# A change to a kernel

A Trainium2 kernel in raw Bass. Each change is traced through the code before it is run; then its result is given, and at the end why.

## The inputs

The reference program's inputs, by name, type and shape:

~~~text
L0_attn_x: float32 [4, 512, 256]
L0_attn_Wx: float32 [512, 256]
L0_attn_Wz: float32 [512, 256]
L0_attn_WB: float32 [8192, 256]
L0_attn_WC: float32 [8192, 256]
L0_attn_Wdt: float32 [64, 256]
L0_attn_Wlam: float32 [64, 256]
L0_attn_Wth: float32 [4096, 256]
L0_attn_A_log: float32 [64]
L0_attn_Bn_w: float32 [128]
L0_attn_Cn_w: float32 [128]
L0_attn_B_bias: float32 [64, 128]
L0_attn_C_bias: float32 [64, 128]
L0_attn_Wout: float32 [256, 512]
L0_ffn_Wr: float32 [64, 256]
L0_ffn_Wg: float32 [64, 256, 96]
L0_ffn_Wu: float32 [64, 256, 96]
L0_ffn_Wd: float32 [64, 96, 256]
~~~

## The kernel

This version passes the check below. Parts that the changes do not touch are left out, as marked.

~~~python
from contextlib import ExitStack, nullcontext
import numpy as np
import concourse.bass as bass
from concourse import mybir
F32 = mybir.dt.float32
F32R = mybir.dt.float32r
I32, U32 = mybir.dt.int32, mybir.dt.uint32
ALU = mybir.AluOpType
ACT = mybir.ActivationFunctionType
AX_X = mybir.AxisListType.X
P = 128
BATCH, SEQ, D = 4, 512, 256
SG = 2
KD = D // P
NE, NI, TOPK = 64, 96, 8
# ... lines 16 to 25 stand in the diff
NC = SEQ // CL
DIN = NH * HP
KI = DIN // P
UN = 4
# ... lines 30 to 36 left out
class Signal:
    def __init__(self, every, ctx, nc, name, ahead=0, unit=1):
        self.sem, self.first, self.unit = ctx.enter_context(nc.semaphore(name)), 1 + ahead, unit
        every.append(self)
    def at(self, n):
        return n * self.unit + self.first
def split_matmul(e, dst, pairs, start, stop):
    n, c, ins = len(pairs) * 3, 0, None
    for (ah, al), (mh, ml) in pairs:
        for a, m in ((ah, mh), (al, mh), (ah, ml)):
            ins = e.matmul(dst, a, m, start=start and c == 0, stop=stop and c == n - 1,
# ... lines 48 to 50 left out
def build(nc, x_in, w_gu, w_down, w_router, w_att, w_x, w_z, w_dtl, w_dth, a_log, w_out, bias_in, norm_w_in,
          rank_in, ident_in, cst_in, out):
    with ExitStack() as ctx:
        signals = []
        def ev(name, ahead=0):
            return Signal(signals, ctx, nc, name, ahead)
# ... lines 57 to 62 left out
        bank = [ctx.enter_context(nc.psum_tensor(f"bank{i}", [P, SEQ], F32)) for i in range(8)]
        sb = sb_in(ctx)
# ... lines 65 to 72 left out
        wr_sb = sb("wr_sb", [P, KD, NE])
# ... lines 74 to 79 left out
        cst = sb("cst", [P, at_col])
        constant = lambda n: cst[:, CST[n][0]:CST[n][0] + CST[n][1]]
        one_hot = constant("one_hot")
        before, every = sb("before", [P, P], F32R), sb("every", [P, P], F32R)
# ... lines 84 to 90 stand in the diff
            sb = sb_in(ffn_ctx)
            wgu = sb("wgu", [P, NE, KD, NI2])
# ... lines 93 to 99 stand in the diff
            rank_raw = xt[1][:, :, :].rearrange("p t d -> p (t d)")[:, 0:2 * P + 2]
            xg = [xh[:, :, :].bitcast(F32).rearrange("p k (b d) -> p (k b) d", d=D), xl[:, :, :].bitcast(F32).rearrange("p k (b d) -> p (k b) d", d=D),
                  sb("xg2", [P, 4, D])]
            slot, nth, fourth = (sb(n, [P, RT * TOPK]) for n in ("slot", "nth", "fourth"))
            wd = [sb(f"wd{i}", [NI, D]) for i in range(NWD)]
# ... lines 105 to 107 left out
            ys = [sb(f"ys{i}", [P, 4, D]) for i in range(NYS)]
            acc = [sb(f"acc{i}", [P, D]) for i in range(2)]
            with ExitStack() as route_ctx:
                sb = sb_in(route_ctx)
                xn1, xc1, sq1 = (sb(n, [P, KD, SEQ]) for n in ("xn1", "xc1", "sq1"))
# ... lines 113 to 119 stand in the diff
        xbc = [sb(f"xbc{i}", [P, 4, SEQ]) for i in range(4)]
        rot = [sb(f"rot{i}", [P, 4, SEQ]) for i in range(2)]
        tmp = sb("tmp", [P, 4, SEQ])
        cs_sn = [sb(f"cs_sn{i}", [P, 2, SEQ]) for i in range(2)]
# ... lines 124 to 139 left out
        wb_raw, th_raw = keep[:, 0:4, :].rearrange("p t d -> p (t d)"), sb("th_raw", [P, D])
        acc4, ykq = keep[:, 4:8, :], sb("ykq", [P, D])
        stage = [ykq, th_raw]
# ... lines 143 to 172 left out
        row_dram = nc.dram_tensor("row_dram", [NP, 2, ROWW], F32, kind="Internal").ap()
        rr_dram = [nc.dram_tensor(f"rr_dram{i}", [8, SEQ], F32, kind="Internal").ap() for i in range(2)]
        a_const, a_x = arr("a_const"), arr("a_x")
        a_wgu, a_out = arr("a_wgu"), arr("a_out")
        a_zf, a_sc = [arr(f"a_zf{i}") for i in range(NH2)], soft("a_sc")
        a_sp = [soft(f"a_sp{i}") for i in range(2)]
        a_xg, a_wd, a_ys = ([arr(f"{n}{i}") for i in range(c)] for n, c in (("a_xg", NXG), ("a_wd", NWD), ("a_ys", NYS)))
        a_yk = [soft(f"a_yk{i}") for i in range(TOPK)]
# ... lines 181 to 183 left out
        e_lg, e_sub, e_ex, e_chain, e_mask, e_rank, e_tc, e_row = (
            ev(n) for n in "e_lg e_sub e_ex e_chain e_mask e_rank e_tc e_row".split())
        e_idx, e_owner, e_w8, e_xtT, e_xt = (ev(n) for n in "e_idx e_owner e_w8 e_xtT e_xt".split())
        e_xgT, e_xe, e_gu, e_sl, e_hh, e_hTm, e_hT, e_dn, e_ys = (
# ... lines 188 to 201 left out
        def layernorm_pe(e, r, streams):
# ... lines 203 to 213 left out
            for r, x, xc, sq, xn, h, l, std, rstd, mb, vb in runs:
                e.wait_ge(e_rstd.sem, e_rstd.at(r + 1))
                for t in range(TT):
                    ins = e.matmul(mb[:, t * P:(t + 1) * P], rstd[:, t:t + 1].to_broadcast([P, P]), ident[:, :], start=True, stop=True)
                ins.then_inc(e_rb.sem, 1)
        def layernorm_dve(e, r, streams, b=None):
            runs = [(r + i, x) + LN_TILES[i] for i, x in enumerate(streams)]
            for r, x, xc, sq, xn, h, l, std, rstd, mb, vb in runs:
                e.wait_ge(e_mean.sem, e_mean.at(r + 1))
                for k in range(KD):
                    ins = e.tensor_tensor(xc[:, k, :], x(k), mb[:, :], ALU.subtract)
# ... lines 225 to 228 left out
            for r, x, xc, sq, xn, h, l, std, rstd, mb, vb in runs:
                e.wait_ge(e_rb.sem, e_rb.at(r + 1))
                for k in range(KD):
                    e.tensor_tensor(xn[:, k, 0:SEQ], xc[:, k, :], mb[:, :], ALU.mult).then_inc(e_xn.sem, 1)
            for r, x, xc, sq, xn, h, l, std, rstd, mb, vb in runs if b is not None else ():
                for k in range(KD):
                    e.wait_ge(e_xh.sem, e_xh.at(KD * b + k + 1))
                    e.tensor_tensor(l[:, k, :], xn[:, k, 0:SEQ], h[:, k, :].bitcast(F32), ALU.subtract).then_inc(e_xl.sem, 1)
        def layernorm_act(e, r, streams, b=None):
# ... lines 238 to 242 left out
                e.wait_ge(e_var.sem, e_var.at(r + 1))
                e.activation(std[:, :], vb[:, 0:TT], ACT.Sqrt, bias=eps_ln[:, 0:1]).then_inc(e_std.sem, 1)
            for r, x, xc, sq, xn, h, l, std, rstd, mb, vb in runs if b is not None else ():
# ... lines 246 to 252 stand in the diff
        xTb, gub, hTb, dnb, aTb = bank[0:2], bank[2:4], bank[4], bank[5:7], bank[7]
        half_streams = lambda h: [stream(h * SG + s) for s in range(SG)]
        per_half = lambda a, h, n: a[:, h * n:h * n + n] if isinstance(h, int) else a[:, bass.ds(h * n, n)]
        def route_pe(e, g, h, r):
            e.wait_ge(e_xt.sem, e_xt.at(4 * g))
            e.wait_ge(e_owner.sem, e_owner.at(g))
            layernorm_pe(e, r, half_streams(h))
            for s in range(SG):
                x = (xn, xn1)[s]
                e.wait_ge(e_xn.sem, e_xn.at(KD * (r + s + 1)))
                for t in range(TT):
                    for k in range(KD):
                        ins = e.matmul(lgb[:, (s * TT + t) * NE:(s * TT + t + 1) * NE], x[:, k, t * P:(t + 1) * P], wr_sb[:, k, :],
# ... lines 266 to 276 left out
            for t in range(RT - 1):
                n = RT - 1 - t
                e.matmul(rkb[:, (t + 1) * NE:].rearrange("p (t n) -> p t n", n=NE), every[:, :],
                         chosen[:, t, :].unsqueeze(1).to_broadcast([P, n, NE]), start=False, stop=t == RT - 2, skip_group_check=True)
            for t in range(RT):
                ins = e.matmul(cntb, every[:, :], chosen[:, t, :], start=t == 0, stop=t == RT - 1)
            ins.then_inc(e_rank.sem, 1)
            e.wait_ge(e_tc.sem, e_tc.at(g + 1))
            e.transpose(rowb, ecol[:, 0:1], ident[:, :]).then_inc(e_row.sem, 1)
        def route_act(e, g, h, r):
            layernorm_act(e, r, half_streams(h))
            e.wait_ge(e_sub.sem, e_sub.at(g + 1))
            e.activation(ex[:, :, :], lg[:, :, :], ACT.Exp).then_inc(e_ex.sem, 1)
            for p in range(4):
                e.wait_ge(e_xtT.sem, e_xtT.at(4 * g + p + 1))
                e.activation(xt[h][:, 2 * p:2 * p + 2, :].rearrange("p t d -> p (t d)"), xtb[p][:, :], ACT.Copy).then_inc(e_xt.sem, 1)
# ... lines 293 to 299 stand in the diff
                slots = slot8[:, :, k:k + 1].to_broadcast([P, RT, NE])
                ins = e.tensor_tensor(ex[:, :, :], lg[:, :, :], slots, ALU.is_equal)
            elif i % 3 == 1:
                ins = e.scalar_tensor_tensor(ex[:, :, :], ex[:, :, :], 0.5, comb[:, :, :], ALU.mult, ALU.mult)
            else:
                ins = e.tensor_reduce(per_half(w8, h, RT)[:, :, k], ex[:, :, :], AX_X, ALU.add)
            ins.then_inc(e_mt.sem, 1)
            e.wait_ge(e_mt.sem, e_mt.at(g * 3 * TOPK + i + 1))
        def route_dve(e, g, h, r):
            n = [0]
            def step(ins, alone=False):
                ins.then_inc(e_chain.sem, 1)
                n[0] += 1
                e.wait_ge(e_chain.sem, e_chain.at(g * CHAIN + n[0]))
                if alone:
                    e.nop(nofuse=True)
            layernorm_dve(e, r, half_streams(h))
            logits = lgb[:, 0:RT * NE].rearrange("p (t n) -> p t n", t=RT)
            wide = lambda a: a[:, :].unsqueeze(2).to_broadcast([P, RT, NE])
            per_expert = lambda a: a[:, :].unsqueeze(1).to_broadcast([P, RT, NE])
            e.wait_ge(e_lg.sem, e_lg.at(SG * (g + 1)))
            step(e.tensor_reduce(lmax[:, :], logits, AX_X, ALU.max))
            e.tensor_tensor(lg[:, :, :], logits, wide(lmax), ALU.subtract).then_inc(e_sub.sem, 1)
            e.wait_ge(e_ex.sem, e_ex.at(g + 1))
            e.nop(nofuse=True)
            for t in range(RT):
                ins = e.max(top[:, t, :], ex[:, t, :])
            step(ins, True)
            for t in range(RT):
                ins = e.match_replace(rest[:, t, :], top[:, t, :], ex[:, t, :], -1.0)
            step(ins)
            e.tensor_scalar(chosen[:, :, :], rest[:, :, :], 0.0, None, ALU.is_lt).then_inc(e_mask.sem, 1)
            step(e.scalar_tensor_tensor(comb[:, :, :], rest[:, :, :], 0.0, ex[:, :, :], ALU.is_lt, ALU.mult))
            step(e.tensor_reduce(wsum[:, :], comb[:, :, :], AX_X, ALU.add))
            step(e.reciprocal(wrec[:, :], wsum[:, :]))
# ... lines 335 to 348 stand in the diff
            step(ins)
            step(e.tensor_scalar(slot[:, :], slot8[:, :, :].rearrange("p t k -> p (t k)"), -1.0, None, ALU.add))
            for part, rows in ((nth, P), (fourth, 4 * P)):
                step(e.tensor_scalar(part[:, :], slot[:, :], 1.0 / rows, -0.5 + 0.5 / rows, ALU.mult, ALU.add))
                step(e.tensor_scalar(part[:, :], part[:, :], MAGIC, None, ALU.add))
                step(e.tensor_scalar(part[:, :], part[:, :], -MAGIC, None, ALU.add))
            step(e.tensor_scalar(fourth[:, :], fourth[:, :], 4.0 * P - 4.0, None, ALU.mult))
# ... lines 356 to 362 stand in the diff
                    owner_dve(e, g, h)
            if h == 1:
                owner_dve(e, g, h)
            e.nop(nofuse=True).then_inc(e_w8.sem, 1)
            assert n[0] <= CHAIN
            for _ in range(CHAIN - n[0]):
                e.sem_inc(e_chain.sem, 1)
        GI = {0: 0, 2: 1, 3: 2}
        def scattered(e, h, c):
            if h == 1:
                e.wait_ge(a_sc.sem, a_sc.at(RT * TOPK * (c + 1)))
            for i in range(2 if h == 0 else 0):
                e.wait_ge(a_sp[i].sem, a_sp[i].at(RT * TOPK // 2 * (c + 1)))
        def scatter_pool(e, g, t):
            h = g % NH2
# ... lines 378 to 399 stand in the diff
            e.wait_ge(a_yk[k].sem, a_yk[k].at(u + 1))
            if k == 0:
                if u >= 2:
                    e.wait_ge(e_aT.sem, e_aT.at(u - 1))
                e.tensor_scalar(acc[u % 2][:, :], yk[:, k, :], w, None, ALU.mult).then_inc(e_cm.sem, 1)
            else:
                e.wait_ge(e_cm.sem, e_cm.at(u * TOPK + k))
                e.scalar_tensor_tensor(acc[u % 2][:, :], yk[:, k, :], w, acc[u % 2][:, :], ALU.mult, ALU.add).then_inc(e_cm.sem, 1)
        def token_pe(e, g, t):
            u = GI[g] * RT + t
            e.wait_ge(e_cm.sem, e_cm.at((u + 1) * TOPK))
            e.wait_ge(e_xo.sem, e_xo.at(u))
            for m in range(KD):
                ins = e.transpose(aTb[:, m * P:(m + 1) * P], acc[u % 2][:, m * P:(m + 1) * P], ident[:, :])
            ins.then_inc(e_aT.sem, 1)
        def token_dve(e, g, t):
# ... lines 416 to 426 stand in the diff
                if n % 4 == 0:
                    e.wait_ge(a_xg[f % NXG].sem, a_xg[f % NXG].at(f // NXG + 1))
                if B + n >= 2:
                    e.wait_ge(e_xe.sem, e_xe.at(B + n - 1))
                for k in range(KD):
                    ins = e.transpose(xTb[n % 2][:, k * P:(k + 1) * P], xg[f % NXG][:, n % 4, k * P:(k + 1) * P], ident[:, :])
                ins.then_inc(e_xgT.sem, 1)
            def gate_up(n, v):
                e.wait_ge(e_xe.sem, e_xe.at(B + n + 1))
# ... lines 436 to 442 stand in the diff
                e.wait_ge(e_hh.sem, e_hh.at(B + n + 1))
                e.wait_ge(e_hT.sem, e_hT.at(B + n))
                e.transpose(hTb[0:NI, 0:P], hh[n % 2][:, :], ident[:, :]).then_inc(e_hTm.sem, 1)
            def down(n):
                e.wait_ge(e_hT.sem, e_hT.at(B + n + 1))
                e.wait_ge(a_wd[n % NWD].sem, a_wd[n % NWD].at((B + n) // NWD + 1))
# ... lines 449 to 454 stand in the diff
            v = owners(0)
            x_in_feature_rows(0)
            for n in range(LB + 2):
                if n + 1 < LB:
                    x_in_feature_rows(n + 1)
                if n < LB:
                    gate_up(n, v[n % 4])
                if 0 <= n - 1 < LB:
                    h_in_rows(n - 1)
                if n >= 2:
# ... lines 465 to 473 stand in the diff
                e.wait_ge(e_xgT.sem, e_xgT.at(B + n + 1))
# ... lines 475 to 488 stand in the diff
                e.wait_ge(e_sl.sem, e_sl.at(B + n + 1))
                if B + n >= 2:
                    e.wait_ge(e_hTm.sem, e_hTm.at(B + n - 1))
                e.tensor_tensor(hh[n % 2][:, :], sg[n % 2][:, :], gub[n % 2][:, NI:NI2], ALU.mult).then_inc(e_hh.sem, 1)
            def hidden_rows(n):
                e.wait_ge(e_hTm.sem, e_hTm.at(B + n + 1))
# ... lines 495 to 546 stand in the diff
            load_down(1, v[1])
            if c == 0:
                e.wait_ge(e_w8.sem, e_w8.at(NH2))
            load_x(0)
            load_x(1)
            for n in range(LB + 4):
                if n + 2 < LB:
# ... lines 554 to 558 left out
                if n % 4 == 0 and n + 8 < LB:
                    load_x(n // 4 + 2)
        def ffn_pe(e, c, r):
# ... lines 562 to 564 left out
            for t in range(RT if c else 0):
                token_pe(e, NH2 * c + 1, t)
# ... lines 567 to 570 left out
        def ffn_dve(e, c, r):
# ... lines 572 to 574 left out
            for t in range(RT if c else 0):
                for k in range(TOPK):
                    combine_dve(e, NH2 * c + 1, t, k)
                token_dve(e, NH2 * c + 1, t)
        def ffn_pool(e, c):
            for t in range(RT if c == 0 else 0):
                scatter_pool(e, NH2 * c, t)
            for t in range(RT):
                scatter_pool(e, NH2 * c + 1, t)
            for t in range(RT):
                gather_pool(e, NH2 * c, t)
            for t in range(RT if c else 0):
# ... lines 587 to 593 stand in the diff
                e.dma_start(wgu[:, n], w_gu[:, n]).then_inc(a_wgu.sem, 16)
            if c == 0:
                zero_fill_sp(e, 1, 1)
            blocks_sp(e, c)
        e_gc, e_ic, e_az, e_tk, e_xst = (ev(n) for n in "e_gc e_ic e_az e_tk e_xst".split())
        a_gk = soft("a_gk")
        gathers = lambda b: isinstance(b, int)
        def index_pool(e, n, q, j, first):
            c = bass.ds(first + q, 1) if not isinstance(first + q, int) else slice(first + q, first + q + 1)
            e.tensor_copy(ic[j % 2][:, :], idx[:, c]).then_inc(e_ic.sem, 1)
            e.wait_ge(e_ic.sem, e_ic.at(n + 1))
            e.nop(nofuse=True)
        def gather_turn_pool(e, b, n, q, j):
# ... lines 607 to 613 stand in the diff
            c = RT * TOPK + b * NP + q
            w = w[:, c:c + 1] if isinstance(c, int) else w[:, bass.ds(c, 1)]
            acc = acc4[:, tile, :].rearrange("p a d -> p (a d)")
            e.wait_ge(e_az.sem, e_az.at(b + 1))
            e.wait_ge(a_gk.sem, a_gk.at(n + 1))
            e.nop(nofuse=True)
            e.scalar_tensor_tensor(acc, ykq[:, :], w, acc, ALU.mult, ALU.add).then_inc(e_gc.sem, 1)
# ... lines 621 to 627 left out
        def tokens_dve(e, b):
            e.wait_ge(e_tk.sem, e_tk.at(b + 1))
            for i in range(2):
                x = xs[:, SG + b, :, i * 2 * P:(i + 1) * 2 * P].rearrange("p m (t c) -> p m t c", t=2)
                e.tensor_tensor(x, x, bank[6 + i][:, :].rearrange("p (t m c) -> p m t c", t=2, m=KD), ALU.add)
        def stage_act(e, b, n, q, it, j):
            tile = (b - SG) * TT + (it >> 1)
            e.wait_ge(a_sp[j % 2].sem, a_sp[j % 2].at(RT * TOPK // 2 + (b - SG) * (NP // 2) + it * 2 + j // 2))
            e.nop(nofuse=True)
            e.activation(stage[j % 2][:, :], keep[:, bass.ds(tile, 1), :].rearrange("p a d -> p (a d)"), ACT.Copy).then_inc(e_xst.sem, 1)
        def scatter_turn_pool(e, b, n, q, it, j):
            e.wait_ge(a_sp[j % 2].sem, a_sp[j % 2].at(RT * TOPK // 2 + (b - SG) * (NP // 2) + it * 2 + j // 2))
            e.nop(nofuse=True)
# ... lines 641 to 653 stand in the diff
        a_wb, a_th = [arr(f"a_wb{i}") for i in range(2)], [arr(f"a_th{i}") for i in range(2)]
        a_aw, a_tw = arr("a_aw"), arr("a_tw")
        a_wbr, a_thr = arr("a_wbr"), arr("a_thr")
        a_wst, a_tst = [arr(f"a_wst{i}") for i in range(2)], [arr(f"a_tst{i}") for i in range(2)]
        e_wbh, e_wbs, e_thh, e_ths = (ev(n) for n in "e_wbh e_wbs e_thh e_ths".split())
        is_first = lambda b: isinstance(b, int) and b == 0
        pair_of = lambda a, q: a[q] if isinstance(q, int) else a[bass.ds(q, 1)].rearrange(
            "a p w -> (a p) w" if len(a.shape) == 3 else "a p h w -> (a p) h w")
        e_th, e_tu, e_cum = ev("e_th", 1), ev("e_tu"), ev("e_cum")
        e_rnd, e_nfr, e_afr, e_cs = ev("e_rnd"), ev("e_nfr"), ev("e_afr"), ev("e_cs")
        e_xb, e_xcc = ev("e_xb"), ev("e_xcc", 2)
        e_t, e_R, e_D, e_xw, e_xp = ev("e_t", 6), ev("e_R"), ev("e_D"), ev("e_xw"), ev("e_xp")
        e_G, e_M, e_bte, e_bt = ev("e_G"), ev("e_M", 1), ev("e_bte"), ev("e_bt", 4)
        e_S, e_sm, e_H, e_Y, e_yev = ev("e_S", 1), ev("e_sm"), ev("e_H", 2), ev("e_Y", 3), ev("e_yev")
        e_pj, e_X, e_sqs, e_ssm, e_sr = ev("e_pj", 4), ev("e_X", 2), ev("e_sqs", 2), ev("e_ssm", 2), ev("e_sr")
        e_rl, e_p1, e_p2, e_p3, e_p4, e_p5, e_pc = (ev(n) for n in "e_rl e_p1 e_p2 e_p3 e_p4 e_p5 e_pc".split())
        e_z, e_sz, e_yT, e_gt, e_o = (ev(n) for n in "e_z e_sz e_yT e_gt e_o".split())
        W = [bank[4], bank[5], bank[6], bank[7]]
# ... lines 672 to 708 left out
        def prep_act(e, b):
# ... lines 710 to 727 left out
            e.activation(neg_a[:, :], neg_a[:, :], ACT.Copy, scale=-1.0).then_inc(e_pc.sem, 1)
# ... lines 729 to 738 left out
            src = W[2][CL:P, :].rearrange("p (k a q) -> p k q a", k=NC, a=2)
            e.activation(decay_t[CL:P, :, :, :], src, ACT.Copy).then_inc(e_p3.sem, 1)
# ... lines 741 to 747 left out
        def prep_dve(e, b):
            n = [0]
            def step(ins):
                ins.then_inc(e_pd.sem, 1)
                n[0] += 1
                e.wait_ge(e_pd.sem, e_pd.at(b * PREP_STEPS + n[0]))
# ... lines 754 to 771 left out
            e.scalar_tensor_tensor(dth, W[0][0:NH, :], 0.0, sp_l[0:NH, 0, :], ALU.max, ALU.add).then_inc(e_p6.sem, 1)
# ... lines 773 to 786 left out
            e.tensor_copy(end_rows[:, :, 1:NC], ends.unsqueeze(1).to_broadcast([NH, 32, NC - 1])).then_inc(e_p4.sem, 1)
# ... lines 788 to 798 left out
            for t in range(TT):
                e.wait_ge(e_p2.sem, e_p2.at(TT * b + t + 1))
                src = xbanks[t][:, :].rearrange("p (n d) -> p n d", n=NH)
# ... lines 802 to 829 left out
        def wb_high_act(e, q, j, stored):
# ... lines 831 to 837 left out
            e.activation(wb[j % 2][:, 0, :], wb_raw[:, :], ACT.Copy).then_inc(e_wbh.sem, 1)
        def wb_low_dve(e, q, j):
            e.wait_ge(e_wbh.sem, e_wbh.at(q + 1))
            e.tensor_tensor(wb[j % 2][:, 1, :], wb_raw[:, :], wb[j % 2][:, 0, :].bitcast(F32), ALU.subtract).then_inc(e_wbs.sem, 1)
        def th_high_act(e, q, j, stored):
# ... lines 843 to 849 left out
            e.activation(th[j % 2][:, 0, :], th_raw[:, :], ACT.Copy).then_inc(e_thh.sem, 1)
        def th_low_dve(e, q, j):
            e.wait_ge(e_thh.sem, e_thh.at(q + 1))
            e.tensor_tensor(th[j % 2][:, 1, :], th_raw[:, :], th[j % 2][:, 0, :].bitcast(F32), ALU.subtract).then_inc(e_ths.sem, 1)
        def attn_load_sp(e, b):
            wb_load_sp(e, b, 0, 0)
            th_load_sp(e, b, 0, 0)
            for dst, src in ((wx_sb, w_x), (wdtl_sb, w_dtl), (wdth_sb, w_dth),
                             (bias, bias_in), (norm_w, norm_w_in), (neg_a, a_log)):
                e.dma_start(dst[:], src).then_inc(a_aw.sem, 16)
# ... lines 860 to 876 left out
        def prep_sp(e, b):
            e.wait_ge(e_p4.sem, e_p4.at(b + 1))
            e.nop(nofuse=True)
            for a in range(2):
# ... lines 881 to 883 left out
                for kp in range(2):
                    dst = row_dram[:, kp, SEQ + a * (SEQ // 2):SEQ + (a + 1) * (SEQ // 2)]
                    s4 = hrow[r, SEQ:2 * SEQ].rearrange("p (t k c) -> p t k c", t=TT, k=2)
                    e.dma_start(dst.rearrange("q (t c) -> q t c", t=TT), s4[:, :, kp, :]).then_inc(a_roww.sem, 16)
# ... lines 888 to 893 left out
        def row_sp(e, dst, q, cols, sem):
            for a in range(2):
                src = row_dram[q] if isinstance(q, int) else row_dram[bass.ds(q, 1)].rearrange("a r w -> (a r) w")
                half = slice(CL * a, CL * a + CL)
                e.dma_start(dst[half, :], src[a:a + 1, cols].to_broadcast([CL, cols.stop - cols.start])).then_inc(sem, 16)
# ... lines 899 to 912 left out
        def T_dve1(e, m, j, cnt):
            e.wait_ge(e_th.sem, e_th.at(m + 1))
            e.wait_ge(a_dt[j % 2].sem, a_dt[j % 2].at(2 * cnt))
            e.scalar_tensor_tensor(W[2][:, :], W[2][:, :], float(1 / (2 * np.pi)), dt_bc[j % 2][:, :], ALU.mult, ALU.mult).then_inc(e_tu.sem, 1)
            e.wait_ge(e_tu.sem, e_tu.at(m + 1))
            e.wait_ge(e_nfr.sem, e_nfr.at(m))
            e.tensor_tensor_scan(cum[:, :], ones, W[2][:, :], 0.0, ALU.mult, ALU.add).then_inc(e_cum.sem, 1)
        def T_dve2(e, m, j):
# ... lines 921 to 923 left out
            e.scalar_tensor_tensor(nfr[:, :], W[2][:, :], MAGIC, cum[:, :], ALU.subtract, ALU.subtract).then_inc(e_nfr.sem, 1)
# ... lines 925 to 947 left out
        def ss_pe(e, m, j):
            if j % 2 == 0:
                e.wait_ge(e_sr.sem, e_sr.at(m // 2 if isinstance(m, int) else m >> 1))
# ... lines 951 to 966 left out
        def A_dve(e, m, types):
            for ty in types:
                e.wait_ge(e_X.sem, e_X.at(4 * m + 2 * ty + 2))
                e.wait_ge(e_ssm.sem, e_ssm.at(2 * (m - 1) + ty + 1))
                e.tensor_tensor(sqs[:, ty, :], XBANK[1][:, :], sqt[:, ty, :], ALU.add).then_inc(e_sqs.sem, 1)
# ... lines 972 to 980 left out
        def R_sp(e, gm, par, cnt):
# ... lines 982 to 993 left out
            for a in range(2):
                src = rr_dram[par].rearrange("(g a) t -> a g t", a=2)[a:a + 1]
                e.dma_start(rr_bc[par][CL * a:CL * a + CL, :, :], src.to_broadcast([CL, 4, SEQ])).then_inc(a_rr[par].sem, 16)
        def F_dve1(e, n, j, cnt):
# ... lines 998 to 1001 left out
            for ty, dst in ((0, e_xb), (1, e_xcc)):
                r = rr_bc[par][:, (j % 2) * 2 + ty, :]
                both = xbc[j][:, 2 * ty:2 * ty + 2, :]
                e.tensor_tensor(both, both, r.unsqueeze(1).to_broadcast([P, 2, SEQ]), ALU.mult).then_inc(dst.sem, 1)
        def F_dve2(e, n, j, cnt):
# ... lines 1007 to 1009 left out
            e.tensor_tensor_scan(dk, constant("shift_mask"), al_bc[j % 2][:, :], 0.0, ALU.add, ALU.mult).then_inc(e_D.sem, 1)
# ... lines 1011 to 1014 left out
            e.scalar_tensor_tensor(xwp[p2][:, :].rearrange("p (c w) -> p c w", w=PW), dend, constant("last_row"),
                                             x1p[j][:, :].rearrange("p (c w) -> p c w", w=PW), ALU.add, ALU.mult).then_inc(e_xw.sem, 1)
        def F_dve3(e, n, j, q, types):
# ... lines 1018 to 1022 left out
            X, R = xbc[j], rot[j % 2]
# ... lines 1024 to 1038 left out
        def own_pool(e, n, q):
# ... lines 1040 to 1043 left out
            e.tensor_tensor(blocks(own), constant("diag_mask").unsqueeze(1).to_broadcast([P, 2 * TT, CL]), r.unsqueeze(2).to_broadcast([P, 2 * TT, CL]), ALU.mult).then_inc(e_own.sem, 1)
        def D_pool(e, n, j):
            e.wait_ge(e_own.sem, e_own.at(n + 1))
            e.wait_ge(e_xw.sem, e_xw.at(n + 1))
            e.tensor_tensor(dks[j % 2], dks[j % 2], own, ALU.add).then_inc(e_Dp.sem, 1)
# ... lines 1049 to 1057 left out
        def K1_pe(e, p, j, with_F, with_T):
# ... lines 1059 to 1062 left out
            for a in range(2):
                dst, h = W[3 if a == 0 else 0], slice(CL * a, CL * a + CL)
# ... lines 1065 to 1077 left out
        def K_act(e, p, j):
            for eo in range(2):
                e.wait_ge(e_bte.sem, e_bte.at(2 * p + eo + 1))
                e.wait_ge(e_S.sem, e_S.at(p))
                e.activation(btr[:, eo, :], W[1 + eo][:, :], ACT.Copy).then_inc(e_bt.sem, 1)
# ... lines 1083 to 1104 left out
        def K_dve2(e, p, j, cnt):
# ... lines 1106 to 1108 left out
            e.tensor_tensor(v(st_in), v(W[3][:, 0:256]),
                                      constant("head_mask").unsqueeze(2).unsqueeze(3).to_broadcast([P, 4, HP, NC - 1]), ALU.mult).then_inc(e_sm.sem, 1)
            e.wait_ge(e_sm.sem, e_sm.at(p + 1))
            e.wait_ge(a_end[j % 4].sem, a_end[j % 4].at(2 * cnt))
            e.tensor_tensor_scan(st[:, :], end_bc[j % 4][:, :], st_in, 0.0, ALU.mult, ALU.add).then_inc(e_H.sem, 1)
# ... lines 1114 to 1131 left out
        def Y_dve(e, p, q4, n, nfr_done):
# ... lines 1133 to 1139 left out
            e.tensor_tensor(y4(ytmp), y4(YB[CL:P, :]), dec, ALU.mult).then_inc(e_ym.sem, 1)
# ... lines 1141 to 1415 left out
        def tail_dve(e, b, s):
            e.wait_ge(e_Y.sem, e_Y.at((b + 1) * NP))
            for f in range(KI):
                e.wait_ge(e_sz.sem, e_sz.at(KI * b + f + 1))
                e.wait_ge(e_yT.sem, e_yT.at(KI * b + f + 1))
                e.tensor_tensor(gated[:, f, :], silu_z[f], bank[f][:, :], ALU.mult).then_inc(e_gt.sem, 1)
# ... lines 1422 to 1431 left out
        def start_signals(e, n):
            for v in signals[n::5]:
                if v.first:
                    e.sem_inc(v.sem, v.first)
# ... lines 1436 to 1458 left out
        def _(e):
# ... lines 1460 to 1463 left out
            e.activation(col[:, :], rank_raw[:, 2 * P:], ACT.Copy).then_inc(e_init.sem, 1)
# ... lines 1465 to 1498 left out
        def _(e):
            start_signals(e, 3)
            e.memset(xg[2][:, :, :], 0.0)
# ... lines 1502 to 1515 left out
                    end_phase(e, b + 1 + scan // SG)
            ffn_dve(e, 1, LNF + BATCH)
            end_phase(e, BATCH + 2)
# ... lines 1519 to 1525 stand in the diff
            e.dma_start(cst[:, :], cst_in).then_inc(a_const.sem, 16)
            for s in range(BATCH):
                e.dma_start(xs[:, s], seq_of(x_in, s)).then_inc(a_x.sem, 16)
# ... lines 1529 to 1549 left out
def arrays_of(a):
# ... lines 1551 to 1554 left out
    def tiles(w, eo):
        w = w.reshape(NP, 2, -1, eo, D).transpose(0, 3, 4, 1, 2).reshape(NP, eo, KD, P, P)
# ... lines 1557 to 1602 left out
~~~

## The check

Each version is built for the chip and then run in the instruction-level simulator with its race detector on. The run must end, and the outputs must be finite and agree with the reference within bounds. A version can fail by a data race, a semaphore race, a deadlock, NaN or inf, wrong values, a read of memory that it has not written, or a refusal by the build. The simulator fills memory that was never written with NaN and refuses most reads of bytes that still belong to an earlier tile.

## Change 1, to the kernel above

~~~diff
--- before.py
+++ after.py
@@ -16,10 +16,11 @@
 TT = SEQ // P
 RT = SG * TT
 NH2 = BATCH // SG
-NBK = 2 * NE
+NRB = 2 * NE
+LB = NRB + NE
 NXG, NWD, NYS = 3, 4, 3
 NI2 = 2 * NI
-SLOTS = NBK * P
+SLOTS = LB * P
 NH, HP, NS = 64, 8, 128
 NP = NH // 2
 CL = 64
@@ -84,7 +85,10 @@
         col = sb("col", [P, 2])
         idx = sb("idx", [P, NH2 * RT * TOPK], U32)
         w8 = sb("w8", [P, NH2 * RT, TOPK])
-        owner = sb("owner", [1, NH2 * NBK], I32)
+        owner = sb("owner", [1, NRB], I32)
+        need = sb("need", [1, NE // 4], I32)
+        rest0 = sb("rest0", [P, NE])
+        full0, own0 = sb("full0", [P, 1]), sb("own0", [P, 1])
         keep = sb("keep", [P, RT, D])
         ic = [sb(f"ic{i}", [P, 1], U32) for i in range(2)]
         with ExitStack() as ffn_ctx:
@@ -93,7 +97,9 @@
             std1, rstd1 = sb("std1", [P, TT]), sb("rstd1", [P, TT])
             lmax, wsum, wrec = sb("lmax", [P, RT]), sb("wsum", [P, RT]), sb("wrec", [P, RT])
             top, slot8 = sb("top", [P, RT, TOPK]), sb("slot8", [P, RT, TOPK])
-            nblk, cumb, base, past = (sb(n, [P, NE]) for n in ("nblk", "cumb", "base", "past"))
+            nblk, cumb, base, past, delta, limit, part_of = (
+                sb(n, [P, NE]) for n in ("nblk", "cumb", "base", "past", "delta", "limit", "part_of"))
+            needf = sb("needf", [1, NE // 4])
             ecol = sb("ecol", [P, 1])
             xt = [keep, sb("xt1", [P, RT, D])]
             yk = keep
@@ -113,7 +119,7 @@
                 lg, ex, rest = (sb(n, [P, RT, NE]) for n in ("lg", "ex", "rest"))
                 comb = rest
                 chosen = sb("chosen", [P, RT, NE], F32R)
-        xd, yd = ([nc.dram_tensor(f"{n}{i}", [SLOTS, D], F32, kind="Internal").ap() for i in range(NH2)] for n in ("xd", "yd"))
+        xd, yd = (nc.dram_tensor(n, [SLOTS, D], F32, kind="Internal").ap() for n in ("xd", "yd"))
         watt_dram = nc.dram_tensor("watt_dram", [NP, P, 2, ATW], F32R, kind="Internal").ap().bitcast(F32)
         attn_ctx = ctx
         sb = sb_in(attn_ctx)
@@ -246,7 +252,7 @@
                 for k in range(KD):
                     e.wait_ge(e_xn.sem, e_xn.at(KD * r + k + 1))
                     e.activation(h[:, k, :], xn[:, k, 0:SEQ], ACT.Copy).then_inc(e_xh.sem, 1)
-        CHAIN = 36
+        CHAIN = 46
         pe_regs, sp_regs = [], []
         lgb, rkb, cntb, rowb = bank[0], bank[1], bank[0][:, 0:NE], bank[0][0:1, P:2 * P]
         xtb = [bank[6], bank[7], bank[2], bank[3]]
@@ -293,7 +299,7 @@
         e_mt = ev("e_mt")
         def owner_dve(e, g, h):
             e.wait_ge(e_row.sem, e_row.at(g + 1))
-            e.tensor_scalar(per_half(owner, h, NBK), rowb, float(NE - 1), None, ALU.min).then_inc(e_owner.sem, 1)
+            e.tensor_scalar(owner[:, :], rowb, float(NE - 1), None, ALU.min).then_inc(e_owner.sem, 1)
         def match_dve(e, g, h, i):
             k = i // 3
             if i % 3 == 0:
@@ -335,14 +341,40 @@
             step(e.tensor_tensor(comb[:, :, :], comb[:, :, :], wide(wrec), ALU.mult))
             e.wait_ge(e_rank.sem, e_rank.at(g + 1))
             e.wait_ge(e_mask.sem, e_mask.at(g + 1))
-            step(e.tensor_scalar(nblk[:, :], cntb, 1.0 / P, 0.5 - 1.0 / (2 * P), ALU.mult, ALU.add))
+            step(e.tensor_tensor_scan(part_of[:, :], col[:, 1:2].to_broadcast([P, NE]), col[:, 1:2].to_broadcast([P, NE]),
+                                      float(NRB - 1), ALU.mult, ALU.add))
+            if h == 0:
+                step(e.tensor_scalar(nblk[:, :], cntb, 1.0 / P, -0.5 + 1.0 / (2 * P), ALU.mult, ALU.add))
+            else:
+                step(e.scalar_tensor_tensor(nblk[:, :], cntb, -float(P), rest0[:, :], ALU.add, ALU.add))
+                step(e.tensor_scalar(nblk[:, :], nblk[:, :], 0.0, None, ALU.max))
+                step(e.tensor_scalar(nblk[:, :], nblk[:, :], 1.0 / P, 0.5 - 1.0 / (2 * P), ALU.mult, ALU.add))
             step(e.tensor_scalar(nblk[:, :], nblk[:, :], MAGIC, None, ALU.add))
             step(e.tensor_scalar(nblk[:, :], nblk[:, :], -MAGIC, None, ALU.add))
             step(e.tensor_tensor_scan(cumb[:, :], col[:, 1:2].to_broadcast([P, NE]), nblk[:, :], 0.0, ALU.mult, ALU.add))
-            step(e.tensor_tensor(base[:, :], cumb[:, :], nblk[:, :], ALU.subtract))
-            step(e.tensor_scalar(base[:, :], base[:, :], float(P), 1.0, ALU.mult, ALU.add))
+            if h == 0:
+                step(e.scalar_tensor_tensor(rest0[:, :], nblk[:, :], -float(P), cntb, ALU.mult, ALU.add))
+                step(e.tensor_scalar(limit[:, :], nblk[:, :], float(P), None, ALU.mult))
+                step(e.tensor_scalar(full0[:, :], cumb[:, NE - 1:NE], 1.0, None, ALU.mult))
+                step(e.tensor_tensor(base[:, :], cumb[:, :], nblk[:, :], ALU.subtract))
+                step(e.tensor_tensor(delta[:, :], part_of[:, :], cumb[:, :], ALU.subtract))
+                step(e.tensor_scalar(base[:, :], base[:, :], float(P), 1.0, ALU.mult, ALU.add))
+                step(e.tensor_scalar(delta[:, :], delta[:, :], float(P), None, ALU.mult))
+                step(e.tensor_scalar(needf[:, :], part_of[0:1, 3:NE:4], full0[0:1, 0:1], float(NRB - 1), ALU.subtract, ALU.is_gt))
+                e.tensor_scalar(need[:, :], needf[:, :], 16.0 * (RT * TOPK - 1), 16.0 * (RT * TOPK * (g // NH2) + 1), ALU.mult, ALU.add)
+            else:
+                step(e.tensor_scalar(limit[:, :], rest0[:, :], -1.0, float(P), ALU.mult, ALU.add))
+                step(e.tensor_scalar(cumb[:, :], cumb[:, :], full0[:, 0:1], None, ALU.add))
+                step(e.tensor_tensor(delta[:, :], cumb[:, :], nblk[:, :], ALU.subtract))
+                step(e.scalar_tensor_tensor(base[:, :], part_of[:, :], float(P), rest0[:, :], ALU.mult, ALU.add))
+                step(e.scalar_tensor_tensor(delta[:, :], delta[:, :], -1.0, part_of[:, :], ALU.add, ALU.subtract))
+                step(e.tensor_scalar(base[:, :], base[:, :], 1.0, None, ALU.add))
+                step(e.tensor_scalar(delta[:, :], delta[:, :], float(P), None, ALU.mult))
             ranks = rkb[:, :].rearrange("p (t n) -> p t n", t=RT)
+            step(e.tensor_tensor(ex[:, :, :], ranks, per_expert(limit), ALU.is_ge))
+            step(e.tensor_tensor(ex[:, :, :], ex[:, :, :], per_expert(delta), ALU.mult))
             step(e.tensor_tensor(lg[:, :, :], ranks, per_expert(base), ALU.add))
+            step(e.tensor_tensor(lg[:, :, :], lg[:, :, :], ex[:, :, :], ALU.add))
             step(e.tensor_tensor(lg[:, :, :], lg[:, :, :], chosen[:, :, :].bitcast(F32), ALU.mult), True)
             for t in range(RT):
                 ins = e.max(slot8[:, t, :], lg[:, t, :])
@@ -356,7 +388,11 @@
             step(e.scalar_tensor_tensor(fourth[:, :], nth[:, :], 1.0 - 4.0 * P, fourth[:, :], ALU.mult, ALU.add))
             e.scalar_tensor_tensor(per_half(idx, h, RT * TOPK), slot[:, :], 4.0, fourth[:, :], ALU.mult, ALU.add).then_inc(e_idx.sem, 1)
             step(e.tensor_scalar(past[:, :], cumb[:, :], col[:, 0:1], None, ALU.is_le))
-            e.tensor_reduce(ecol[:, :], past[:, :], AX_X, ALU.add).then_inc(e_tc.sem, 1)
+            step(e.tensor_reduce(ecol[:, :], past[:, :], AX_X, ALU.add))
+            if h == 0:
+                e.scalar_tensor_tensor(own0[:, :], ecol[:, :], float(NE), ecol[:, :], ALU.is_lt, ALU.mult).then_inc(e_tc.sem, 1)
+            else:
+                e.tensor_tensor(ecol[:, :], ecol[:, :], own0[:, :], ALU.max).then_inc(e_tc.sem, 1)
             for i in range(3 * TOPK if h == 0 else 0):
                 match_dve(e, g, h, i)
                 if i == 2:
@@ -378,22 +414,20 @@
             if t == 0:
                 e.wait_ge(e_idx.sem, e_idx.at(g + 1))
                 e.wait_ge(e_xt.sem, e_xt.at(4 * (g + 1)))
-                e.wait_ge(a_zf[h].sem, a_zf[h].at(8))
+                e.wait_ge(a_zf[h].sem, a_zf[h].at(8 - 4 * h))
             for k in range(TOPK):
                 c = (h * RT + t) * TOPK + k
-                if h == 1:
-                    e.wait_ge(e_hh.sem, e_hh.at((g - 1) * NBK + (t * TOPK + k) * 7 // 4))
-                e.indirect_dma_start(xd[h], bass.IndirectOffsetOnAxis(idx[:, c:c + 1], 0), xt[h][:, t, :], None).then_inc((a_sp[k % 2] if h == 0 else a_sc).sem, 16)
+                e.indirect_dma_start(xd, bass.IndirectOffsetOnAxis(idx[:, c:c + 1], 0), xt[h][:, t, :], None).then_inc((a_sp[k % 2] if h == 0 else a_sc).sem, 16)
         def gather_pool(e, g, t):
             h, v = g % NH2, GI[g]
             if t == 0:
                 for i in range(NYS):
-                    e.wait_ge(a_ys[i].sem, a_ys[i].at((NBK // 4 * (g + 1) - i + NYS - 1) // NYS))
+                    e.wait_ge(a_ys[i].sem, a_ys[i].at((LB // 4 * (g // NH2) + (NRB if h == 0 else LB) // 4 - i + NYS - 1) // NYS))
                 scattered(e, 0, g // NH2)
             for k in range(TOPK):
                 c = (h * RT + t) * TOPK + k
                 e.wait_ge(e_cm.sem, e_cm.at((v * RT + t - 1) * TOPK + k + 1 if v + t else 0))
-                e.indirect_dma_start(yk[:, k, :], None, yd[h], bass.IndirectOffsetOnAxis(idx[:, c:c + 1], 0)).then_inc(a_yk[k].sem, 16)
+                e.indirect_dma_start(yk[:, k, :], None, yd, bass.IndirectOffsetOnAxis(idx[:, c:c + 1], 0)).then_inc(a_yk[k].sem, 16)
         def combine_dve(e, g, t, k):
             h, u = g % NH2, GI[g] * RT + t
             w = w8[:, h * RT + t, k:k + 1]
@@ -416,11 +450,16 @@
             u, s, c = GI[g] * RT + t, (g % NH2) * SG + t // TT, slice(t % TT * P, t % TT * P + P)
             e.wait_ge(e_aT.sem, e_aT.at(u + 1))
             e.tensor_tensor(xs[:, s, :, c], xs[:, s, :, c], aTb[:, 0:D].rearrange("p (m c) -> p m c", m=KD), ALU.add).then_inc(e_xo.sem, 1)
-        LB = NH2 * NBK
+        part = lambda n: n - NE if NE <= n < NRB else None
+        listed = lambda n: n if n < NE else n - NE
+        group = lambda q: q if q < NE // 4 else q + NE // 4 if q < NRB // 4 else q - NE // 4
+        tile_end = lambda t: NRB + LATE + TOPK * (t + 1)
         def blocks_pe(e, c):
             B = c * LB
             def owners(n):
-                e.load(pe_regs, owner[0:1, n:n + 4])
+                if part(n) is not None:
+                    return [part(n) + i for i in range(4)]
+                e.load(pe_regs, owner[0:1, listed(n):listed(n) + 4])
                 return [e.snap(v, min_val=0, max_val=NE - 1) for v in pe_regs]
             def x_in_feature_rows(n):
                 f = (B + n) // 4
@@ -436,7 +475,7 @@
                 if B + n >= 2:
                     e.wait_ge(e_hh.sem, e_hh.at(B + n - 1))
                 for k in range(KD):
-                    w = wgu[:, bass.ds(v, 1), k, :].rearrange("p a c -> p (a c)")
+                    w = wgu[:, v, k, :] if isinstance(v, int) else wgu[:, bass.ds(v, 1), k, :].rearrange("p a c -> p (a c)")
                     ins = e.matmul(gub[n % 2][:, 0:NI2], xgT[n % 2][:, k, :], w, start=k == 0, stop=k == KD - 1)
                 ins.then_inc(e_gu.sem, 1)
             def h_in_rows(n):
@@ -449,6 +488,7 @@
                 if B + n >= 2:
                     e.wait_ge(e_ys.sem, e_ys.at(B + n - 1))
                 e.matmul(dnb[n % 2][:, 0:D], hT[n % 2][:, :], wd[n % NWD][:, :], start=True, stop=True).then_inc(e_dn.sem, 1)
+            e.wait_ge(e_owner.sem, e_owner.at(NH2 * (c + 1)))
             e.wait_ge(e_w8.sem, e_w8.at(NH2 * (c + 1)))
             e.wait_ge(e_xt.sem, e_xt.at(4 * NH2 * (c + 1)))
             e.wait_ge(a_wgu.sem, a_wgu.at(4 * (c + 1)))
@@ -465,9 +505,11 @@
                     down(n - 2)
                 if n % 4 == 3 and n + 1 < LB:
                     v = owners(n + 1)
-                if n % 16 == 8 and n > NBK + 16:
-                    token_pe(e, NH2 * c, (n - NBK) // 16 - 1)
-            token_pe(e, NH2 * c, RT - 1)
+                for t in range(RT - 2):
+                    if n == tile_end(t) + 3:
+                        token_pe(e, NH2 * c, t)
+            for t in range(RT - 2, RT):
+                token_pe(e, NH2 * c, t)
         def blocks_act(e, c):
             B = c * LB
             def feature_rows(n):
@@ -475,14 +517,25 @@
                 if B + n >= 2:
                     e.wait_ge(e_gu.sem, e_gu.at(B + n - 1))
                 e.activation(xgT[n % 2][:, :, :].rearrange("p k c -> p (k c)"), xTb[n % 2][:, 0:D], ACT.Copy).then_inc(e_xe.sem, 1)
-            feature_rows(0)
-            for n in range(LB):
-                if n + 1 < LB:
-                    feature_rows(n + 1)
+            def gate(n):
                 e.wait_ge(e_gu.sem, e_gu.at(B + n + 1))
                 if B + n >= 2:
                     e.wait_ge(e_hh.sem, e_hh.at(B + n - 1))
                 e.activation(sg[n % 2][:, :], gub[n % 2][:, 0:NI], ACT.Silu).then_inc(e_sl.sem, 1)
+            def y_out(n):
+                e.wait_ge(e_dn.sem, e_dn.at(B + n + 1))
+                f = (B + n) // 4
+                if n % 4 == 0:
+                    e.wait_ge(a_ys[f % NYS].sem, a_ys[f % NYS].at(f // NYS))
+                e.activation(ys[f % NYS][:, n % 4, :], dnb[n % 2][:, 0:D], ACT.Copy).then_inc(e_ys.sem, 1)
+            feature_rows(0)
+            for n in range(LB + 2):
+                if n + 1 < LB:
+                    feature_rows(n + 1)
+                if n < LB:
+                    gate(n)
+                if n >= 2:
+                    y_out(n - 2)
         def blocks_dve(e, c):
             B = c * LB
             def hidden(n):
@@ -495,52 +548,54 @@
                 if B + n >= 2:
                     e.wait_ge(e_dn.sem, e_dn.at(B + n - 1))
                 e.tensor_copy(hT[n % 2][:, :], hTb[0:NI, 0:P]).then_inc(e_hT.sem, 1)
-            def y_out(n):
-                e.wait_ge(e_dn.sem, e_dn.at(B + n + 1))
-                f = (B + n) // 4
-                if n % 4 == 0:
-                    e.wait_ge(a_ys[f % NYS].sem, a_ys[f % NYS].at(f // NYS))
-                e.tensor_copy(ys[f % NYS][:, n % 4, :], dnb[n % 2][:, 0:D]).then_inc(e_ys.sem, 1)
             for n in range(LB + 2):
                 if n < LB:
                     hidden(n)
                 if 0 <= n - 1 < LB:
                     hidden_rows(n - 1)
-                if n >= 2:
-                    y_out(n - 2)
                 if 4 <= n < 4 + 3 * TOPK:
                     match_dve(e, NH2 * c + 1, 1, n - 4)
-                t = (n - NBK - LATE) // 16
-                if n >= NBK + LATE and n % 2 == 1 and n < LB:
-                    combine_dve(e, NH2 * c, t, (n - LATE) % 16 // 2)
-                if n % 16 == 10 and n > NBK + 16:
-                    token_dve(e, NH2 * c, (n - NBK) // 16 - 1)
-            for k in range(TOPK - LATE // 2, TOPK):
-                combine_dve(e, NH2 * c, RT - 1, k)
+                i = n - NRB - LATE
+                if 0 <= i and n < LB:
+                    combine_dve(e, NH2 * c, i // TOPK, i % TOPK)
+                for t in range(RT - 2):
+                    if n == tile_end(t) + 5:
+                        token_dve(e, NH2 * c, t)
+            token_dve(e, NH2 * c, RT - 2)
+            for i in range(LB - NRB - LATE, RT * TOPK):
+                combine_dve(e, NH2 * c, i // TOPK, i % TOPK)
             token_dve(e, NH2 * c, RT - 1)
-        LATE = 4
+        LATE = 8
         by_four = lambda a, m: a[4 * P * m:4 * P * (m + 1), :].rearrange("(p b) d -> p (b d)", b=4)
         def blocks_sp(e, c):
             B = c * LB
             def owners(n):
-                e.load(sp_regs, owner[0:1, n:n + 4])
-                return [e.snap(v, min_val=0, max_val=NE - 1) for v in sp_regs]
+                if part(n) is not None:
+                    return [part(n) + i for i in range(4)]
+                e.load(sp_regs[0:4], owner[0:1, listed(n):listed(n) + 4])
+                return [e.snap(v, min_val=0, max_val=NE - 1) for v in sp_regs[0:4]]
             def load_x(q):
-                h, m, r = q // (NBK // 4), q % (NBK // 4), B // 4 + q
-                if m == 0:
-                    scattered(e, h, c)
+                r = B // 4 + q
+                if q == 0:
+                    scattered(e, 0, c)
+                if q < NE // 4:
+                    e.load(sp_regs[4:5], need[0:1, q:q + 1])
+                    e.wait_ge(a_sc.sem, e.snap(sp_regs[4], min_val=16, max_val=16 * RT * TOPK * (c + 1)))
+                    e.nop(nofuse=True)
+                if q == NE // 4:
+                    scattered(e, 1, c)
                 if r >= NXG:
                     e.wait_ge(e_xgT.sem, e_xgT.at(4 * (r - NXG + 1)))
-                e.dma_start(xg[r % NXG][:, :, :].rearrange("p b d -> p (b d)"), by_four(xd[h], m)).then_inc(a_xg[r % NXG].sem, 16)
+                e.dma_start(xg[r % NXG][:, :, :].rearrange("p b d -> p (b d)"), by_four(xd, group(q))).then_inc(a_xg[r % NXG].sem, 16)
             def load_down(n, v):
                 if B + n >= NWD:
                     e.wait_ge(e_dn.sem, e_dn.at(B + n - NWD + 1))
-                e.dma_start(wd[n % NWD][:, :], w_down[bass.ds(v, 1), :, :].rearrange("a i d -> (a i) d")).then_inc(a_wd[n % NWD].sem, 16)
+                e.dma_start(wd[n % NWD][:, :], w_down[v] if isinstance(v, int) else w_down[bass.ds(v, 1), :, :].rearrange("a i d -> (a i) d")).then_inc(a_wd[n % NWD].sem, 16)
             def store_y(q):
-                h, m, r = q // (NBK // 4), q % (NBK // 4), B // 4 + q
+                r = B // 4 + q
                 e.wait_ge(e_ys.sem, e_ys.at(4 * (r + 1)))
-                e.dma_start(by_four(yd[h], m), ys[r % NYS][:, :, :].rearrange("p b d -> p (b d)")).then_inc(a_ys[r % NYS].sem, 16)
-            e.wait_ge(a_zf[1].sem, a_zf[1].at(8))
+                e.dma_start(by_four(yd, group(q)), ys[r % NYS][:, :, :].rearrange("p b d -> p (b d)")).then_inc(a_ys[r % NYS].sem, 16)
+            e.wait_ge(a_zf[1].sem, a_zf[1].at(4))
             e.wait_ge(e_owner.sem, e_owner.at(NH2 * (c + 1)))
             v = owners(0)
             load_down(0, v[0])
@@ -587,7 +642,7 @@
                 gather_pool(e, NH2 * c + 1, t)
             if c == 0:
                 for i in range(NYS):
-                    e.wait_ge(a_ys[i].sem, a_ys[i].at((NBK // 4 * NH2 - i + NYS - 1) // NYS))
+                    e.wait_ge(a_ys[i].sem, a_ys[i].at((LB // 4 - i + NYS - 1) // NYS))
         def ffn_sp(e, c):
             for i in range(4):
                 n = slice(i * NE // 4, (i + 1) * NE // 4)
@@ -607,7 +662,7 @@
             e.wait_ge(e_gc.sem, e_gc.at(n))
             e.nop(nofuse=True)
             index_pool(e, n, q, j, RT * TOPK + b * NP)
-            e.indirect_dma_start(ykq[:, :], None, yd[1], bass.IndirectOffsetOnAxis(ic[j % 2][:, 0:1], 0)).then_inc(a_gk.sem, 16)
+            e.indirect_dma_start(ykq[:, :], None, yd, bass.IndirectOffsetOnAxis(ic[j % 2][:, 0:1], 0)).then_inc(a_gk.sem, 16)
         def gather_turn_dve(e, b, n, q, it, j):
             tile = bass.ds(it >> 1, 1) if not isinstance(it, int) else slice(it >> 1, (it >> 1) + 1)
             w = w8[:, :, :].rearrange("p t k -> p (t k)")
@@ -641,13 +696,14 @@
             index_pool(e, n, q, j, (b - SG) * NP)
             e.wait_ge(e_xst.sem, e_xst.at(n - SG * NP + 1))
             e.nop(nofuse=True)
-            e.indirect_dma_start(xd[0], bass.IndirectOffsetOnAxis(ic[j % 2][:, 0:1], 0), stage[j % 2][:, :], None).then_inc(a_sp[j % 2].sem, 16)
+            e.indirect_dma_start(xd, bass.IndirectOffsetOnAxis(ic[j % 2][:, 0:1], 0), stage[j % 2][:, :], None).then_inc(a_sp[j % 2].sem, 16)
         def zero_fill_sp(e, h, w):
-            n = SLOTS // P // 8
-            for i in range(8):
-                dst = xd[h].rearrange("(p b) d -> p (b d)", p=P)[:, i * n * D:(i + 1) * n * D]
-                src = xg[2][:, 0:w, :].rearrange("p a d -> p (a d)").unsqueeze(1).to_broadcast([P, n // w, w * D])
-                e.dma_start(dst.rearrange("p (b d) -> p b d", d=w * D), src).then_inc(a_zf[h].sem, 16)
+            n = NE // 4
+            for first in ((0, NRB) if h == 0 else (NE,)):
+                rows = xd[first * P:(first + NE) * P, :].rearrange("(p b) d -> p (b d)", p=P)
+                for i in range(4):
+                    src = xg[2][:, 0:w, :].rearrange("p a d -> p (a d)").unsqueeze(1).to_broadcast([P, n // w, w * D])
+                    e.dma_start(rows[:, i * n * D:(i + 1) * n * D].rearrange("p (b d) -> p b d", d=w * D), src).then_inc(a_zf[h].sem, 16)
         a_r1, a_r2, a_roww = arr("a_r1"), arr("a_r2"), arr("a_roww")
         a_rr = [arr(f"a_rr{i}") for i in range(2)]
         a_dt, a_al, a_end = [arr(f"a_dt{i}") for i in range(2)], [arr(f"a_al{i}") for i in range(2)], [arr(f"a_end{i}") for i in range(4)]
@@ -1519,7 +1575,7 @@
         @block.sync
         def _(e):
             start_signals(e, 4)
-            sp_regs.extend(e.alloc_register(f"sp_owner{i}") for i in range(4))
+            sp_regs.extend(e.alloc_register(n) for n in ("sp_owner0", "sp_owner1", "sp_owner2", "sp_owner3", "sp_need"))
             e.dma_start(rank_raw[:, :], rank_in).then_inc(a_const.sem, 16)
             e.dma_start(ident[:, :], ident_in).then_inc(a_const.sem, 16)
             e.dma_start(wr_sb[:, :, :], w_router).then_inc(a_const.sem, 16)
~~~

### Trace

1. The diff, hunk by hunk.
 - Constants: `NRB` = 128, `LB` = 192 blocks, `SLOTS` = 24576; `owner` is one list of 128.
 - New SBUF tiles: `need`, `rest0`, `full0`, `own0`, `delta`, `limit`, `part_of`, `needf`.
 - `xd` and `yd` become one DRAM tensor each.
 - `CHAIN` 36 to 46; `owner_dve` writes all of `owner`.
 - `route_dve`: new slot arithmetic; `ecol` merged with `own0`.
 - `scatter_pool` loses its `e_hh` wait; `gather_pool` counts change.
 - PE, SP: constant owners for `part(n)`, `group(q)`; a register wait on `a_sc`; an extra `e_owner` wait.
 - `y_out` moves from DVE to ACT; combines run at every n, `LATE` = 8.
 - `zero_fill_sp` is split by region; one more SP register.

2. Layout. The scan gives `part_of[e]` = 127+1+e = 128+e. `group(q)` maps q 0..15 to itself, 16..31 to 32..47, 32..47 to 16..31. So n 0..63 are physical blocks 0..63, n 64..127 are 128..191 (expert n-64, as `part` says), n 128..191 are 64..127, and `listed(n)` is 64..127 there. The three maps agree, and each group is loaded and stored once.

3. Slots for h = 0. `nblk` uses offset -0.5+1/256: remainder 127 gives k+0.496 and remainder 0 gives k-0.496, both rounding to k, a floor. For rank >= `limit` = 128·nblk, base+delta is (cumb-nblk+part_of-cumb)·128, so the row is part_of·128 + rank - 128·nblk + 1. The later -1.0 removes the 1. Correct.

4. Slots for h = 1. `nblk` is the ceiling of max(cnt-128+rest0, 0)/128. Below `limit` = 128-rest0 the row is part_of·128+rest0+rank. Above it, delta = (start-1-part_of)·128 gives start·128+rank-limit, with start including `full0`. Does the list fit in 128? With R the sum of the remainders, full0 = (8192-R)/128 and the second half needs at most (8192+R)/128. Their sum is at most 128, which fits.

5. Owners. For p < full0 the second pass has ecol 0 and `max` keeps `own0`; for p >= full0 the first pass has 64, which `ALU.is_lt, ALU.mult` turns to 0. Unused entries become 63 by `float(NE - 1), None, ALU.min`. PE reads `ecol` after `e_tc`, and DVE passes `e_row` in `owner_dve` before the next routing overwrites it. PE and SP both wait `e_owner.at(NH2 * (c + 1))`, so the h = 0 list is never used alone.

6. Chain count. h = 0: 7 up to the normalisation, then part_of, nblk, two MAGIC, cumb (12), eight (20), five on ex/lg (25), slot8, slot (27), six (33), two fourth (35), past, ecol (37). h = 1: 7+1+3+2+1 = 14, seven (21), five (26), then twelve more is 38. Both fit 46. Each dependent op is behind a `step` wait, as the Trainium skill's vector page requires for same-engine reads. New operands are legal: no instruction has two PSUM tensors, and widths match (`needf` 16, `part_of[0:1, 3:NE:4]` 16).

7. `need`. 131+4q-full0 > 127 means 4q+3 >= full0: the group holds some position at or past full0. Then need = 16·63+16·(64c+1) = 1024(c+1), every h = 1 scatter; otherwise 16·(64c+1). The write has no increment of its own, but later DVE completions lead to `e_owner`, and SP waits for that before `load_x(0)`; DVE is FIFO. The `a_sc` base value rests on `soft`, whose definition is left out; `min_val=16` is consistent with base 0.

8. Does SP read rows that h = 1 still scatters? With full0 = 20, q = 4 covers 16..19: 19 < 20, so it needs only the small value, and h = 1 has no row there. q = 5 covers 20..23 and waits for all 64. At q = 16 `scattered(e, 1, c)` waits for all, covering the parts and later groups. By actual row addresses nothing overlaps.

9. Is the small wait a semaphore race? 64 scatters add 16 to `a_sc`, and 16·(64c+1) can be met before the rest land. The DMA page of the Trainium skill says an intermediate count does not tell which bytes landed. No access depends on which scatter met it: the rows read are disjoint from h = 1, and h = 0 is covered by `scattered(e, 0, c)`. The remaining exposure is a checker objecting to the form of the wait, or treating an indirect access as touching all of `xd`; neither can be settled from the lines.

10. Zero fill. h = 0 fills blocks 0..63 and 128..191, eight DMAs, matching `at(8 - 4 * h)` = 8; h = 1 fills 64..127, four, matching 4. h = 0 has at most 64 full blocks plus parts, so its scatter never touches the second fill. h = 1 scatters follow on Pool after both waits. 4·16·D columns cover b = 64.

11. `yd`. The h = 0 gather waits for 48c+32 groups: c = 0, slot 0 gives (32+2)//3 = 11 stores (0,3,..,30), right. Stores of q >= 32 go to physical groups 16..31, which h = 0 never reads. A later store on the same `a_ys` follows ACT's wait in `y_out`, so counts do not mix.

12. ACT order: feature_rows(n+1), gate(n), y_out(n-2). At n = 10 y_out(8) waits for dn(8), PE trip 10, which needs hT(8) (DVE trip 9) and ys(6) (ACT trip 8). PE's gate_up(11) needs xe(11), already produced earlier in ACT trip 10. No cycle. At the end trips 192 and 193 emit y_out(190) and y_out(191). `dnb` is ordered by `e_dn` and `e_ys`; ACT may read PSUM.

13. Combines: i = n-136, first at n = 136, last in the loop i = 55 at n = 191, then 56..63. token_pe(0) is at PE trip 147, after combine 7 at DVE trip 143; token_dve(0) at 149. Tile 2's first combine at n = 152 needs aT(0), from 147. token_pe(5) at 187, token_dve(5) at 189. At the tail token_dve(6) precedes combines of tile 7, while PE issues token_pe(6) then (7): no cycle.

14. Can DVE at 136 starve the gather? It needs ys(127). hidden_rows(135) is done, so PE reaches down(135) and SP's load_down(n+2), which needs dn(n-2), can pass up to SP trip 137. The store's line is left out, but group 31's data exist by ACT trip 129.

15. Removing the `e_hh` wait lets h = 1 scatter at once; its source `xt[1]` is covered by `e_xt`, its target by steps 8 and 10. Pool issues it before the h = 0 gather, so SP's full wait on `a_sc` depends on no block: no deadlock.

16. Space: persistent bytes change by -512+64+256+8 = -184 per partition; the FFN region grows by 3·256+64 = 832. Small; the total cannot be formed.

17. Weighing. Arithmetic, counts and queue orders all close. The riskiest new access is the load of an early group of the shared `xd` while h = 1 scatters into it; `e.wait_ge(a_sc.sem, e.snap(sp_regs[4], ...))` with `need` closes it by row. What stays open is a checker that judges indirect accesses by whole tensor (a data race), then the partial-count wait. The forecast is a pass.

Verdict before the run: it passes the check (chance of passing: 68 in 100).

### Result

The version failed with a semaphore race.

~~~text
SemaphoreRace: SP (I-30654) waits for semaphore $106 a_sc >= 16, which can be met by Pool (I-21078) (incremented it to 16) and also by Pool (I-21177) (incremented it to 544): on hardware the wait may pass after either.
~~~

## Trying a fix

The SP wait is the one in `load_x` on `a_sc` for the value in `need`. With c = 0 and no group dependence it is 16·(64·0+1) = 16. Pool's first h = 1 scatter brings `a_sc` to 16; another Pool scatter brings it to 544 = 34·16. Nothing orders the second after the wait or after the first scatter's increment. Step 9 saw the partial count but called the fault open. The changed `need` formula and register wait caused it.

A repair must offer only values whose uncounted increments are ordered. Dropping the +1 would make a wait for 0, which counts nothing. Instead Pool can wait for all 64 scatters, then raise a separate signal once per pass. SP then waits for its old or new value, and Pool raises the new one after the old.

~~~diff
--- before.py
+++ after.py
@@ -297,5 +297,5 @@
                 e.wait_ge(e_xtT.sem, e_xtT.at(4 * g + p + 1))
                 e.activation(xt[h][:, 2 * p:2 * p + 2, :].rearrange("p t d -> p (t d)"), xtb[p][:, :], ACT.Copy).then_inc(e_xt.sem, 1)
-        e_mt = ev("e_mt")
+        e_mt, e_all = ev("e_mt"), ev("e_all")
         def owner_dve(e, g, h):
             e.wait_ge(e_row.sem, e_row.at(g + 1))
@@ -362,5 +362,5 @@
                 step(e.tensor_scalar(delta[:, :], delta[:, :], float(P), None, ALU.mult))
                 step(e.tensor_scalar(needf[:, :], part_of[0:1, 3:NE:4], full0[0:1, 0:1], float(NRB - 1), ALU.subtract, ALU.is_gt))
-                e.tensor_scalar(need[:, :], needf[:, :], 16.0 * (RT * TOPK - 1), 16.0 * (RT * TOPK * (g // NH2) + 1), ALU.mult, ALU.add)
+                e.tensor_scalar(need[:, :], needf[:, :], 1.0, float(e_all.at(g // NH2)), ALU.mult, ALU.add)
             else:
                 step(e.tensor_scalar(limit[:, :], rest0[:, :], -1.0, float(P), ALU.mult, ALU.add))
@@ -581,5 +581,5 @@
                 if q < NE // 4:
                     e.load(sp_regs[4:5], need[0:1, q:q + 1])
-                    e.wait_ge(a_sc.sem, e.snap(sp_regs[4], min_val=16, max_val=16 * RT * TOPK * (c + 1)))
+                    e.wait_ge(e_all.sem, e.snap(sp_regs[4], min_val=e_all.at(0), max_val=e_all.at(c + 1)))
                     e.nop(nofuse=True)
                 if q == NE // 4:
@@ -637,4 +637,6 @@
             for t in range(RT):
                 scatter_pool(e, NH2 * c + 1, t)
+            scattered(e, 1, c)
+            e.nop(nofuse=True).then_inc(e_all.sem, 1)
             for t in range(RT):
                 gather_pool(e, NH2 * c, t)
~~~

The small wait now counts the start increment and any earlier pass; Pool's one new increment comes after those, likely through the start-up ordering that the other signals use. The large wait covers all 64 scatters. Pool's added wait precedes gathers that already need blocks past SP's full wait, so no cycle appears. Risks are one more semaphore, and a hidden data race if unordered loads and indirect scatters of `xd` are judged by whole tensor. Chance of passing: 66 in 100.

The patched version ran through, but was refused by a rule of the check.

~~~text
loaded_wait: it waits on a semaphore against a value that is loaded from memory and that nothing bounds; a chip waits for ever on a negative one: load it with value_load(min_val=, max_val=), which asserts them, or wait against max(value, 0): ['SP_SP_sp_need_snap_30656', 'SP_SP_sp_need_snap_30662', 'SP_SP_sp_need_snap_30673', 'SP_SP_sp_need_snap_30711', 'SP_SP_sp_need_snap_30753', 'SP_SP_sp_need_snap_30795', 'SP_SP_sp_need_snap_30837', 'SP
~~~

### A second try, on top of the first

The first race is gone: the version ran through, so `e_all` served. What shows now is a rule of the check that the race had hidden. In `load_x`, `e.load(sp_regs[4:5], need[0:1, q:q + 1])` fetches the wait value, and `e.snap` states bounds but asserts none. Each name in the message, `SP_SP_sp_need_snap_30656` onward, is such a value; the list is cut at its end. The change's register wait on `a_sc` had the same form.

DVE writes only `e_all.at(c)` or `e_all.at(c + 1)`, 1 or 2 in the first pass and 2 or 3 in the second. `value_load` with those bounds asserts them before the wait. The owner loads index arrays and feed no wait, so they stay; the register `sp_need` has no further use.

~~~diff
--- before.py
+++ after.py
@@ -580,6 +580,5 @@
                     scattered(e, 0, c)
                 if q < NE // 4:
-                    e.load(sp_regs[4:5], need[0:1, q:q + 1])
-                    e.wait_ge(e_all.sem, e.snap(sp_regs[4], min_val=e_all.at(0), max_val=e_all.at(c + 1)))
+                    e.wait_ge(e_all.sem, e.value_load(need[0:1, q:q + 1], min_val=e_all.at(c), max_val=e_all.at(c + 1)))
                     e.nop(nofuse=True)
                 if q == NE // 4:
@@ -1578,5 +1577,5 @@
         def _(e):
             start_signals(e, 4)
-            sp_regs.extend(e.alloc_register(n) for n in ("sp_owner0", "sp_owner1", "sp_owner2", "sp_owner3", "sp_need"))
+            sp_regs.extend(e.alloc_register(f"sp_owner{i}") for i in range(4))
             e.dma_start(rank_raw[:, :], rank_in).then_inc(a_const.sem, 16)
             e.dma_start(ident[:, :], ident_in).then_inc(a_const.sem, 16)
~~~

The loaded value is asserted to lie between the two values that DVE can write, which is the remedy the message names, and the wait itself is unchanged, so the cured race stays cured. The main risk is `value_load` itself: its first argument is assumed to be the one-element slice, and each of its 32 uses on SP may claim a register. The values and data paths already ran through, so a pass is likely. Chance of passing: 76 in 100.

The patched version passed the check.

The pass confirms that `e_all` removes the semaphore race and that `value_load` meets the bounding rule; the patched version was not run on a chip. It cures the fault and keeps the early loads. It gives up one semaphore and a Pool wait for all 64 scatters before the gathers. The start-up ordering in the first forecast was a guess at left-out lines, and no run tested it alone.

## Why change 1 failed

For a wait for at least a count, an increment that it did not count, but that could meet it in place of a counted one, must be ordered after the wait or after the counted increments; the semaphore-race check enforces this. Before the change, SP waited for every scatter of a half before its first load.

The check also refuses a wait against a loaded value that nothing bounds, because a chip waits for ever on a negative one: the value needs asserted bounds, or the wait must be against max(value, 0).

Only the checker objects: at the small value no h = 1 row lies in the group, and every value that DVE writes to `need` is positive. The assertion of the second patch therefore changes no value that the wait uses.

The trace in hindsight. Step 9 asked the right question, "Is the small wait a semaphore race?", and closed it with "No access depends on which scatter met it". That answers whether data are harmed, not whether the increments are ordered. "neither can be settled from the lines" was false for this half: step 7 had the value 16·(64c+1), step 9 the 64 increments of 16, and step 15 had Pool issuing the scatters at once. Those facts together are the failure.

Step 17 ranked a whole-tensor data race ahead of the partial count. No run shows that race: the patched version passes while the small wait still lets SP load early groups of `xd` beside the h = 1 scatters. The disjoint rows of step 8 fit that pass. Step 7's base of 0 is borne out by the message, where the first increment reaches 16.

Step 7 also noted `min_val=16` and did not ask whether `e.snap` asserts it. The second run showed that the check wants a loaded wait value bounded. The recounts of steps 3, 6, 13 and 16 hold.

To carry over. When a change makes a wait use a partial count on a semaphore that several DMAs in flight increment, and the uncounted increments are ordered neither after the wait nor after the counted ones, it is a semaphore race under this check even if the bytes accessed are disjoint. Wait for the full count, or let one engine wait for it and raise a separate signal; if the wait value is loaded from memory, assert its bounds or wait against max(value, 0).
